# A change to a kernel

A Trainium2 kernel in raw Bass. Each change is traced through the code before it is run; then its result is given, and at the end why.

## The inputs

From the reference program:

~~~python
kernel_name = 'mk_decoder_preln_d2_seqx_r4_6996e3'
~~~

The reference program's inputs, by name, type and shape:

~~~text
x: float32 [32, 128, 256]
ctx_1024: float32 [32, 128, 256]
fside_BxS2_0: float32 [32, 128]
L0_attn_Wq: float32 [256, 256]
L0_attn_bq: float32 [256]
L0_attn_Wk: float32 [256, 256]
L0_attn_bk: float32 [256]
L0_attn_Wv: float32 [256, 256]
L0_attn_bv: float32 [256]
L0_attn_Wo: float32 [256, 256]
L0_attn_bo: float32 [256]
L0_attn_scale: float32 [1]
L0_xattn_Wq_w: float32 [256, 256]
L0_xattn_Wq_b: float32 [256]
L0_xattn_Wk_w: float32 [256, 256]
L0_xattn_Wk_b: float32 [256]
L0_xattn_Wv_w: float32 [256, 256]
L0_xattn_Wv_b: float32 [256]
L0_ffn_router_w: float32 [256, 8]
L0_ffn_router_b: float32 [8]
L0_ffn_expert_w: float32 [8, 256, 256]
L0_ffn_expert_b: float32 [8, 256]
L1_attn_W_qkv: float32 [256, 768]
L1_attn_W_out: float32 [256, 256]
L1_xattn_Wq: float32 [256, 256]
L1_xattn_Wkv: float32 [256, 512]
L1_xattn_Wo: float32 [256, 256]
L1_xattn_q_norm_w: float32 [16]
L1_xattn_k_norm_w: float32 [16]
L1_ffn_clip_x: float32 [1]
L1_ffn_clip_down: float32 [1]
L1_ffn_w_gate: float32 [704, 256]
L1_ffn_w_up: float32 [704, 256]
L1_ffn_w_down: float32 [256, 704]
~~~

## The kernel

This version passes the check below. Parts that the changes do not touch are left out, as marked.

~~~python
import numpy as np
import concourse.bass as bass
from concourse import mybir
from contextlib import ExitStack
F32 = mybir.dt.float32
BF16 = mybir.dt.bfloat16
U32 = mybir.dt.uint32
ALU = mybir.AluOpType
ACT = mybir.ActivationFunctionType
AX = mybir.AxisListType
B, S, D = 32, 128, 256
P = 128
KC = D // P
H, HD = 16, 16
HG = 4
# ... lines 16 to 21 left out
ROUND = 1.5 * 2.0 ** 23
# ... lines 23 to 26 left out
def waits(eng, sem, value):
    if isinstance(value, int) and value <= 0:
        return
    eng.wait_ge(sem, value)
def pipeline(eng, body, depth, turn=2, count=B):
    last = count + depth - 1
    head = 1 + turn if turn > 2 else 2 * turn
    steady = (count - head) // turn * turn
    for t in range(head):
        body(t, t % turn, lambda s, t=t: 0 <= t - s < count)
    with eng.Fori(head, head + steady - turn + 1, turn) as t:
        for i in range(turn):
            body(t + i, (head + i) % turn, lambda s: True)
    for t in range(head + steady, last):
        body(t, t % turn, lambda s, t=t: 0 <= t - s < count)
# ... lines 42 to 49 left out
def seq(x, b):
    if isinstance(b, int):
        return x[:, b, :]
    return x[:, bass.ds(b, 1), :].rearrange("p a d -> p (a d)")
# ... lines 54 to 57 left out
class Norm:
    def __init__(self, ctx, nc, name, sem):
# ... lines 60 to 62 left out
        self.rstd = ctx.enter_context(nc.sbuf_tensor(f"{name}_rstd", [P, 2, 1], F32))
        self.mean_done = sem("mean_done")
        self.eps_added = sem("eps_added")
        self.rstd_done = sem("rstd_done")
def norm_statistics(dve, n, k, x, b, par):
    waits(dve, n.rstd_done, b - 1)
    dve.bn_stats(n.stats[:, par, :], seq(x, b))
    dve.drain()
    dve.bn_aggr(n.mean_var[:, par, :], n.stats[:, par, :]).then_inc(n.mean_done, 1)
def norm_rstd(pool, n, k, b, par):
    pool.wait_ge(n.mean_done, b + 1)
    pool.tensor_tensor(n.var_eps[:, par, :], n.mean_var[:, par, 1:2], k.eps[:, 0:1], ALU.add).then_inc(n.eps_added, 1)
    pool.wait_ge(n.eps_added, b + 1)
# ... lines 76 to 82 stand in the diff
            return ctx.enter_context(nc.sbuf_tensor(f"{name}_{n}", shape, dt))
        def bank(n):
            return ctx.enter_context(nc.psum_tensor(f"{name}_{n}", [P, 512], F32))
        def sem(n):
            sems.append(ctx.enter_context(nc.semaphore(f"{name}_{n}")))
            return sems[-1]
        rotated = rope is not None or batch_rope is not None
        norm = Norm(ctx, nc, name, sem)
        xn = sb("xn", [P, 2, D])
        xn_t = sb("xn_t", [P, 2, KC, S])
        if ctx_t is not None:
            c_t = sb("c_t", [P, 2, KC, S])
# ... lines 95 to 109 stand in the diff
        neg_max = sb("neg_max", [P, 2, HG, 4])
        total = sb("total", [P, 2, HG, 4])
        share = sb("share", [P, 2, HG, 4])
        probs = sb("probs", [P, 2, HG, 4, S])
        probs_t = sb("probs_t", [P, 2, 4, S])
        o_t = sb("o_t", [P, KC, S])
        xv_bank, qk_bank, oo_bank, qkt_bank = map(bank, ("xv_bank", "qk_bank", "oo_bank", "qkt_bank"))
        score_banks = [bank(f"scores{i}") for i in range(2)]
        pt_banks = [bank(f"pt{i}") for i in range(2)]
        xn_tp, v_p = xv_bank[:, 0:D], xv_bank[:, D:2 * D]
        o_tp, out_p = oo_bank[:, 0:D], oo_bank[:, D:2 * D]
        (v_zeroed, xn_done, xn_tp_done, xn_t_done, qk_p_done, v_p_done, v_done, qk_done, cos_done,
         sin_done, rot_done, qkt_p_done, qk_t_done, scores_done, max_done,
         exp_done, share_done, probs_done, pt_p_done, pt_done, pv_done, o_t_done, out_p_done,
         x_biased, x_done) = map(sem, (
             "v_zeroed", "xn_done", "xn_tp_done", "xn_t_done", "qk_p_done", "v_p_done", "v_done",
# ... lines 126 to 131 stand in the diff
            def _(sp):
                def load(b, par):
                    waits(sp, v_p_done, b - 1)
                    src = ctx_t[b] if isinstance(b, int) else \
                        ctx_t[bass.ds(b, 1)].rearrange("a d t -> (a d) t")
                    sp.dma_start(c_t[:, par, :, :], src.rearrange("(c p) t -> p c t", p=P)
                                 ).then_inc(c_loaded[par], 16)
                load(0, 0)
                load(1, 1)
                with sp.Fori(2, B - 1, 2) as t:
                    load(t, 0)
                    load(t + 1, 1)
        @block.tensor
        def _(pe):
            for s, n in loads:
# ... lines 147 to 153 stand in the diff
                                         start=c == 0, stop=c == KC - 1)
                elif rotated:
                    for c in range(KC):
                        pe.matmul(qk_bank[:, 0:D], xn_t[:, par, c, :], w_in[:, c, 0:D],
                                  start=c == 0, stop=c == KC - 1)
                    pe.wait_ge(c_loaded[par], 8 * (b - par) + 16)
                    for c in range(KC):
                        last = pe.matmul(qk_bank[:, D:2 * D], c_t[:, par, c, :], w_in[:, c, D:2 * D],
                                         start=c == 0, stop=c == KC - 1)
                else:
                    for f in range(2 * KC):
                        for c in range(KC):
                            last = pe.matmul(qk_bank[:, f * S:(f + 1) * S],
                                             w_in[:, c, f * P:(f + 1) * P], xn_t[:, par, c, :],
                                             start=c == 0, stop=c == KC - 1)
                last.then_inc(qk_p_done, 1)
                src = xn_t if ctx_t is None else c_t
                for c in range(KC):
                    last = pe.matmul(v_p, src[:, par, c, :], w_in[:, c, 2 * D:3 * D],
                                     start=c == 0, stop=c == KC - 1)
                last.then_inc(v_p_done, 1)
            def scores(b, par, g):
                ring = score_banks[g % 2]
                waits(pe, exp_done, 4 * b + g - 1)
                if g == 0:
                    pe.wait_ge(qk_t_done, b + 1)
                if mask is not None:
                    pe.matmul(ring[:], k.ident_bf[:], mask[:, None, :].broadcast_to([P, 4, S]),
                              start=True, stop=True)
                for j, h in enumerate(group_heads(g)):
                    c, _, half = head_rows(h)
                    strip = slice(32 * g, 32 * g + 32)
                    last = pe.matmul(ring[:, j * S:(j + 1) * S], q_t[strip, par, c, :],
                                     k_t[strip, par, half, c, :], start=mask is None,
                                     stop=True, skip_group_check=mask is not None)
# ... lines 189 to 201 stand in the diff
                for j, h in enumerate(group_heads(g)):
                    c, _, half = head_rows(h)
                    last = pe.matmul(o_tp[32 * g:32 * g + 32, c * S:(c + 1) * S], v[:, vbuf, h, :],
                                     probs_t[:, g % 2, j, :], start=half == 0, stop=half == 1,
# ... lines 206 to 221 stand in the diff
                    pe.wait_ge(xn_done, b + 1)
                    waits(pe, v_done, b)
                    for c in range(KC):
# ... lines 225 to 368 stand in the diff
                    waits(act, pt_p_done, 4 * b - 4)
                for j in range(4):
                    last = act.activation(probs[:, par, g, j, :], score_banks[g % 2][:, j * S:(j + 1) * S],
                                          ACT.Exp, bias=neg_max[:, par, g, j:j + 1],
# ... lines 373 to 392 stand in the diff
                    b = t - 1
                    act.wait_ge(xn_tp_done, b + 1)
# ... lines 395 to 435 stand in the diff
                    src = qk[:].rearrange("p (a h f d) -> p a h f d", a=2, h=H, f=2)
                    for f in range(2):
                        last = pool.tensor_tensor(dst[:, :, :, f, :], src[:, :, :, 1 - f, :],
                                                  sin[:, :, f, :][:, :, None, :].broadcast_to(
                                                      [P, 2, H, HD // 2]), ALU.mult)
                    last.then_inc(sin_done, 1)
                if live(1) and out_bias is not None:
                    b = t - 1
                    pool.wait_ge(xn_done, b + 1)
                    pool.tensor_tensor(seq(x, b), seq(x, b), out_bias[:], ALU.add
# ... lines 446 to 452 stand in the diff
    with ExitStack() as ctx:
        sems = []
        def sb(n, shape, dt=F32):
            return ctx.enter_context(nc.sbuf_tensor(f"{name}_{n}", shape, dt))
        def bank(n):
            return ctx.enter_context(nc.psum_tensor(f"{name}_{n}", [P, 512], F32))
        def sem(n):
            sems.append(ctx.enter_context(nc.semaphore(f"{name}_{n}")))
            return sems[-1]
        norm = Norm(ctx, nc, name, sem)
# ... lines 463 to 465 left out
        q_t = sb("q_t", [P, 2, KC, S])
        k_t = sb("k_t", [P, 2, KC, S])
        v = sb("v", [P, 4, D])
        neg_max = sb("neg_max", [P, 2, 1])
        total = sb("total", [P, 2, 1])
        share = sb("share", [P, 4, 1])
        probs = sb("probs", [P, 2, S])
        probs_t = sb("probs_t", [P, 2, S])
# ... lines 474 to 476 left out
        c_loaded = [sem(f"c_loaded{i}") for i in range(2)]
        (xn_done, xn_tp_done, xn_t_done, q_p_done, k_p_done, v_p_done, v_done, q_t_done, k_t_done,
         scores_done, max_done, exp_done, share_done, pt_p_done, pt_done, out_p_done, x_done) = map(
             sem, ("xn_done", "xn_tp_done", "xn_t_done", "q_p_done", "k_p_done", "v_p_done", "v_done",
                   "q_t_done", "k_t_done", "scores_done", "max_done", "exp_done", "share_done",
                   "pt_p_done", "pt_done", "out_p_done", "x_done"))
        blocks = ctx.enter_context(ExitStack())
        block = blocks.enter_context(nc.Block())
        @block.sync
        def _(sp):
            def load(b, par):
                waits(sp, k_p_done, b - 1)
                src = ctx_t[b] if isinstance(b, int) else \
# ... lines 490 to 498 left out
        def _(pe):
            for s, n in loads:
                pe.wait_ge(s, n)
            def body(t, phase, live):
# ... lines 503 to 520 left out
                if live(3):
                    b = t - 3
                    pe.wait_ge(exp_done, b + 1)
                    waits(pe, pt_done, b)
                    pe.transpose(pt_bank[:, 0:S], probs[:, other, :], k.ident[:]).then_inc(pt_p_done, 1)
                if live(1):
                    b = t - 1
                    pe.wait_ge(c_loaded[other], 8 * (b - other) + 16)
                    waits(pe, v_done, b)
# ... lines 530 to 532 left out
                    last.then_inc(v_p_done, 1)
# ... lines 534 to 547 left out
                if live(3):
                    b = t - 3
                    pe.wait_ge(pt_done, b + 1)
                    pe.wait_ge(v_done, b + 1)
                    waits(pe, x_done, b)
                    pe.matmul(out_bank[:, 0:D], probs_t[:, other, :], v[:, (phase - 3) % 4, :],
                              start=True, stop=True).then_inc(out_p_done, 1)
            pipeline(pe, body, 4, 4)
        @block.vector
        def _(dve):
            def body(t, phase, live):
# ... lines 559 to 565 left out
                if live(3):
                    b = t - 3
                    dve.wait_ge(pt_p_done, b + 1)
                    waits(dve, out_p_done, b - 1)
                    dve.tensor_copy(probs_t[:, other, :], pt_bank[:, 0:S]).then_inc(pt_done, 1)
                if live(0):
                    norm_statistics(dve, norm, k, x, t, par)
                if live(1):
                    b = t - 1
                    dve.wait_ge(v_p_done, b + 1)
                    waits(dve, out_p_done, b - 3)
                    dve.tensor_tensor(v[:, (phase - 1) % 4, :], v_bank[:, 0:D], v_bias[:],
                                      ALU.add).then_inc(v_done, 1)
# ... lines 579 to 584 left out
                if live(0):
                    dve.wait_ge(norm.rstd_done, t + 1)
# ... lines 587 to 602 left out
        def _(act):
            def body(t, phase, live):
# ... lines 605 to 611 left out
                if live(2):
# ... lines 613 to 616 left out
                    act.activation(probs[:, par, :], score_bank[:, 0:S], ACT.Exp,
                                   bias=neg_max[:, par, :], accum_out=total[:, par, :]
# ... lines 619 to 639 left out
        def sb(n, shape, dt=F32):
            return ctx.enter_context(nc.sbuf_tensor(f"{name}_{n}", shape, dt))
        def bank(n):
            return ctx.enter_context(nc.psum_tensor(f"{name}_{n}", [P, 512], F32))
        def sem(n):
            sems.append(ctx.enter_context(nc.semaphore(f"{name}_{n}")))
            return sems[-1]
        norm = Norm(ctx, nc, name, sem)
# ... lines 648 to 653 left out
        neg_max = sb("neg_max", [P, 2, 1])
        powers = sb("powers", [P, 2, E])
        total = sb("total", [P, 2, 1])
# ... lines 657 to 668 left out
        blocks = ctx.enter_context(ExitStack())
# ... lines 670 to 793 left out
UT = U * S
# ... lines 795 to 798 left out
def quantised_ffn(nc, name, x, k, w_gate, w_up, w_down, clips, out, loads):
    with ExitStack() as ctx:
        def sb(n, shape, dt=F32, c=ctx):
            return c.enter_context(nc.sbuf_tensor(f"{name}_{n}", shape, dt))
        def bank(n, c, dt=F32):
            return c.enter_context(nc.psum_tensor(f"{name}_{n}", [P, 2048 // (4 if dt == F32 else 2)], dt))
        def sem(n):
            return ctx.enter_context(nc.semaphore(f"{name}_{n}"))
# ... lines 807 to 846 left out
            exps = sb("exps", [P, 2], F32, part)
# ... lines 848 to 957 left out
        with ExitStack() as part:
# ... lines 959 to 1023 left out
            def _(dve):
                dve.memset(hidden_max[:], 0.0).then_inc(zeroed, 1)
                dve.wait_ge(zeroed, 1)
                def body(t, par, live):
                    if live(0):
                        waits(dve, x_ints_done, t)
                        dve.tensor_scalar(rounded[:], unit(xn_all, t), act_inverse[:, 0:1], ROUND,
                                          ALU.mult, ALU.add).then_inc(scaled, 1)
# ... lines 1032 to 1036 left out
                        dve.tensor_scalar(x_ints[:, par, :, :].rearrange("p s d -> p (s d)"),
                                          rounded[:], -ROUND, None, ALU.add).then_inc(x_ints_done, 1)
                    if live(2):
                        u = t - 2
                        for i in range(IC):
                            n = IC * u + i
                            r = rows(i)
                            if isinstance(u, int):
                                dst = hidden[0:r, u, i * UT:(i + 1) * UT]
                                peak = hidden_max[0:r, n:n + 1]
                            else:
                                dst = hidden[0:r, bass.ds(u, 1), i * UT:(i + 1) * UT].rearrange(
# ... lines 1049 to 1052 left out
                            dve.scalar_tensor_tensor(dst, up_banks[i % 2][0:r, :],
                                                     up_scale[0:r, i:i + 1], silu[0:r, i % 2, :],
                                                     ALU.mult, ALU.mult).then_inc(hidden_done, 1)
# ... lines 1056 to 1061 left out
                dve.tensor_scalar(act_scale[:, 1:2], max_bank[:, P:P + 1], sig[:, 1:2], 1.0 / QMAX,
                                  ALU.mult, ALU.mult).then_inc(sc, 1)
                dve.wait_ge(sc, 1)
                dve.reciprocal(act_inverse[:, 1:2], act_scale[:, 1:2])
                dve.tensor_scalar(down_row[:], down_row[:], act_scale[:, 1:2], None, ALU.mult
                                  ).then_inc(sc, 1)
                dve.wait_ge(sc, 2)
        with ExitStack() as part:
# ... lines 1070 to 1073 left out
            h_scaled, h_clipped, h_ints_done, down_done, addend_done, x_done = map(sem, (
                "h_scaled", "h_clipped", "h_ints_done", "down_done", "addend_done", "x_done"))
            stored = [sem(f"stored{i}") for i in range(UNITS)]
# ... lines 1077 to 1080 left out
            def _(dve):
                def body(t, par, live):
                    if live(0):
                        waits(dve, h_ints_done, 2 * t)
                        for i, (r, lo, hi) in enumerate(parts):
                            src = hidden[0:r, t, lo:hi] if isinstance(t, int) else \
                                hidden[0:r, bass.ds(t, 1), lo:hi].rearrange("p a n -> p (a n)")
                            dve.tensor_scalar(h_round[0:r, lo:hi], src, act_inverse[0:r, 1:2], ROUND,
                                              ALU.mult, ALU.add).then_inc(h_scaled, 1)
# ... lines 1090 to 1094 left out
                    if live(1):
                        u = t - 1
                        for s in range(U):
                            n = U * u + s
                            dve.wait_ge(down_done, n + 1)
                            waits(dve, x_done, n - 1)
                            dve.tensor_tensor(addend[:, s % 2, :], out_banks[s][:, 0:D], down_row[:],
                                              ALU.mult).then_inc(addend_done, 1)
                pipeline(dve, body, 2, 2, UNITS)
            @block.scalar
            def _(act):
                def body(t, par, live):
                    if live(0):
                        waits(act, down_done, U * (t - 1))
                        for i, (r, lo, hi) in enumerate(parts):
                            act.wait_ge(h_clipped, 2 * t + i + 1)
                            act.activation(h_ints[0:r, par, lo:hi], h_round[0:r, lo:hi], ACT.Copy,
                                           bias=-ROUND).then_inc(h_ints_done, 1)
# ... lines 1113 to 1126 left out
            def _(pool):
                def body(t, par, live):
                    for s in range(U):
                        n = U * t + s
                        pool.wait_ge(addend_done, n + 1)
                        pool.tensor_tensor(seq(x, n), seq(x, n), addend[:, s % 2, :], ALU.add
                                           ).then_inc(x_done, 1)
                pipeline(pool, body, 1, 2, UNITS)
            @block.sync
            def _(sp):
                for u in range(UNITS):
                    sp.wait_ge(x_done, U * (u + 1))
# ... lines 1139 to 1144 left out
def decoder(nc, a, out):
    with ExitStack() as ctx:
        def sb(n, shape, dt=F32, c=ctx):
            return c.enter_context(nc.sbuf_tensor(n, shape, dt))
        def sem(n):
            return ctx.enter_context(nc.semaphore(n))
        x = sb("x_all", [P, B, D])
        k = Constants()
        k.ident = sb("ident", [P, P])
        k.ident_bf = sb("ident_bf", [P, P], BF16)
        k.ones = sb("ones", [P, P])
        k.minus_half = sb("minus_half", [P, 2 * H])
        k.even_rows = sb("even_rows", [P, 1])
        k.odd_rows = sb("odd_rows", [P, 1])
        k.eps = sb("eps", [P, 1])
        k.rms_eps = sb("rms_eps", [P, 2 * H])
# ... lines 1161 to 1167 stand in the diff
                return sb(n, shape, dt, early)
            causal = big("causal", [P, S], BF16)
            window = big("window", [P, S], BF16)
            l0_rope = big("l0_rope", [P, 4 * HD])
            l1_rope = big("l1_rope", [P, B, 4 * HD])
            weights, loaded = {}, {}
            for n, shape in (("L0_attn_w_in", [P, KC, 3 * D]), ("L0_attn_w_out", [P, KC, D]),
                             ("L0_xattn_w_in", [P, KC, 3 * D]), ("L0_router", [P, KC, E]),
                             ("L0_experts", [P, KC, E * D]), ("L1_attn_w_in", [P, KC, 3 * D]),
# ... lines 1177 to 1179 left out
                loaded[n] = (sem(f"{n}_loaded"), 16)
# ... lines 1181 to 1187 left out
            with ExitStack() as part:
                causal_f = sb("causal_f", [P, S], F32, part)
                window_f = sb("window_f", [P, S], F32, part)
                scale = sb("l0_scale", [P, 1], F32, part)
# ... lines 1192 to 1199 left out
                small = [sem(f"small{i}") for i in range(17)]
                sin_angle, cos_angle, sin_done, chain = map(sem, ("sin_angle", "cos_angle",
# ... lines 1202 to 1217 left out
                row_loads = [sem(f"row{i}") for i in range(4)]
                @block.sync
                def _(sp):
                    for n in ("L0_attn_w_in", "L0_attn_w_out"):
                        sp.dma_start(weights[n][:], a[n].rearrange("(c p) n -> p c n", p=P)
                                     ).then_inc(loaded[n][0], 16)
                    sp.dma_start(x[:, 0:4, :], a["x"][0:4].rearrange("b t d -> t b d")
                                 ).then_inc(x_loaded[0], 16)
                    for i, (n, row) in enumerate(rows_of.items()):
                        sp.dma_start(row[:], spread(a[n], row.shape[1])).then_inc(row_loads[i], 16)
                    sp.dma_start(x[:, 4:B, :], a["x"][4:B].rearrange("b t d -> t b d")
                                 ).then_inc(x_loaded[1], 16)
                    for n in list(weights)[2:]:
                        src = a[n].rearrange("(c p) n -> p c n", p=P)
                        sp.dma_start(weights[n][:], src).then_inc(loaded[n][0], 16)
                @block.scalar
                def _(act):
                    for i, (dst, src) in enumerate(smalls):
                        act.dma_start(dst, src).then_inc(small[i], 16)
                    act.wait_ge(sin_angle, 1)
                    act.activation(sine[:], angle[:], ACT.Sin).then_inc(sin_done, 1)
                    act.wait_ge(cos_angle, 1)
                    act.activation(cosine[:], turns[:], ACT.Sin).then_inc(sin_done, 1)
                @block.vector
                def _(dve):
# ... lines 1243 to 1278 left out
                    dve.wait_ge(sin_done, 2)
                    step(dve.tensor_scalar(minus_sine[:], sine[:], -1.0, None, ALU.mult))
                    half = HD // 2
                    for which in range(2):
                        for f in range(2):
                            w = norm_w[:, which, f * half:(f + 1) * half]
                            v = norm_w[:, which, (1 - f) * half:(2 - f) * half]
                            at = which * HD + f * half
                            dve.tensor_tensor(l1_rope[:, :, at:at + half], cosine[:],
                                              w[:, None, :].broadcast_to([P, B, half]), ALU.mult)
                            last = dve.tensor_tensor(
                                l1_rope[:, :, 2 * HD + at:2 * HD + at + half],
# ... lines 1291 to 1303 stand in the diff
                    expert_bias, [loaded["L0_router"], loaded["L0_experts"]])
            heads_attention(nc, "l1a", x, k, w["L1_attn_w_in"], w["L1_attn_w_out"], mask=window,
                            scale=HD ** -0.5,
                            loads=[loaded["L1_attn_w_in"], loaded["L1_attn_w_out"]])
            heads_attention(nc, "l1x", x, k, w["L1_xattn_w_in"], w["L1_xattn_w_out"],
                            batch_rope=l1_rope, ctx_t=a["ctx_t"],
                            loads=[loaded["L1_xattn_w_in"], loaded["L1_xattn_w_out"]])
        quantised_ffn(nc, "l1f", x, k, a["w_gate"], a["w_up"], a["w_down"], clips, out, [])
PI_PARTS = [6.28125, float(np.float32(0.0019350051879882812)),
            float(TWO_PI - 6.28125 - np.float32(0.0019350051879882812))]
PI_BELOW = float(np.nextafter(np.float32(np.pi), np.float32(0)))
def constants():
    half = HD // 2
    freq = (10000.0 ** (-np.arange(0, HD, 2, dtype=np.float32) / np.float32(HD))).astype(np.float32)
    angle = (np.arange(S, dtype=np.float32)[:, None] * freq).astype(np.float32).astype(np.float64)
    cos, sin = np.cos(angle), np.sin(angle)
    rope = np.concatenate([cos, cos, cos, cos, -sin, sin, -sin, sin], 1).astype(np.float32)
# ... lines 1321 to 1372 left out
~~~

## The check

Each version is built for the chip and then run in the instruction-level simulator with its race detector on. The run must end, and the outputs must be finite and agree with the reference within bounds. A version can fail by a data race, a semaphore race, a deadlock, NaN or inf, wrong values, a read of memory that it has not written, or a refusal by the build. The simulator fills memory that was never written with NaN and refuses most reads of bytes that still belong to an earlier tile. The race detector takes semaphore waits and drains, with what follows from them, as order. Queue order serves between TensorE's matmuls and transposes, except in the row-tile case below; on another engine it does not order a compute instruction's write after an earlier compute instruction's read, whatever the distance. It also counts as data races, when nothing orders them, two engines on one PSUM bank and 32-partition quadrant, reads included; two matmuls from different row tiles of one tiling mode into one bank and quadrant; and two Pool instructions in which different Q7 cores both read or both write the same 16 partitions, the cores being counted from each operand's start partition. A wait on an engine's compute instruction covers its earlier compute instructions. Most reads of SBUF or PSUM bytes last written under another tensor's name are refused, padding included.

## Change 1, to the kernel above

~~~diff
--- before.py
+++ after.py
@@ -76,7 +76,10 @@
     pool.tensor_tensor(n.rstd[:, par, :], n.var_eps[:, par, :], k.minus_half[:, 0:1],
                        ALU.pow).then_inc(n.rstd_done, 1)
 def heads_attention(nc, name, x, k, w_in, w_out, qkv_bias=None, out_bias=None, mask=None,
-                    rope=None, batch_rope=None, ctx_t=None, scale=1.0, loads=()):
+                    rope=None, batch_rope=None, ctx_t=None, scale=1.0, loads=(),
+                    x_arrives={}):
+    SC = 2 if batch_rope is None else 3
+    WV, OUT = SC + 1, SC + 2
     with ExitStack() as ctx:
         sems = []
         def sb(n, shape, dt=F32):
@@ -95,15 +98,15 @@
             c_loaded = [sem(f"c_loaded{i}") for i in range(2)]
         if rotated:
             qk = sb("qk", [P, 2 * D])
-            by_cos = sb("by_cos", [P, 2 * D])
+            by_cos = sb("by_cos", [P, 2, 2 * D])
             by_sin = sb("by_sin", [P, 2 * D])
             qk_rot = sb("qk_rot", [P, 2, 2 * D])
         if batch_rope is not None:
             squares = sb("squares", [P, 2 * D])
             sum_sq = sb("sum_sq", [P, 2 * H])
-            rms = sb("rms", [P, 2 * H])
-            squared, summed, rms_eps, rms_done, rms_used = map(
-                sem, ("squared", "summed", "rms_eps", "rms_done", "rms_used"))
+            rms = sb("rms", [P, 2, 2 * H])
+            squared, summed, rms_eps, rms_done, turned = map(
+                sem, ("squared", "summed", "rms_eps", "rms_done", "turned"))
         q_t = sb("q_t", [P, 2, KC, S])
         k_t = sb("k_t", [P, 2, 2, KC, S])
         v = sb("v", [P, 4, H, 2 * HD])
@@ -126,6 +129,16 @@
              "qk_done", "cos_done", "sin_done", "rot_done", "qkt_p_done", "qk_t_done", "scores_done", "max_done", "exp_done", "share_done", "probs_done",
              "pt_p_done", "pt_done", "pv_done", "o_t_done", "out_p_done", "x_biased", "x_done"))
         blocks = ctx.enter_context(ExitStack())
+        copied = (pt_done, sem("pt_done_by_act"))
+        def pt_copied(b, g):
+            return copied[g % 2], 2 * b + g // 2 + 1
+        blocks = ctx.enter_context(ExitStack())
+        act_copies = qkv_bias is None
+        copied_by_act = sem("copied_by_act")
+        def pt_copied(b, g):
+            if act_copies and g == HG - 1:
+                return copied_by_act, b + 1
+            return pt_done, (HG - act_copies) * b + g + 1
         block = blocks.enter_context(nc.Block())
         if ctx_t is not None:
             @block.sync
@@ -147,7 +160,8 @@
                 pe.wait_ge(s, n)
             def project(b, par):
                 pe.wait_ge(xn_t_done, b + 1)
-                waits(pe, qk_done if rotated else qk_t_done, b)
+                waits(pe, qk_t_done if not rotated else squared if batch_rope is not None else
+                      qk_done, b)
                 if rotated and ctx_t is None:
                     for c in range(KC):
                         last = pe.matmul(qk_bank[:], xn_t[:, par, c, :], w_in[:, c, 0:2 * D],
@@ -189,13 +203,13 @@
                 last.then_inc(scores_done, 1)
             def probs_transposed(b, par, g):
                 pe.wait_ge(probs_done, 4 * b + g + 1)
-                waits(pe, pt_done, 4 * b + g - 1)
+                waits(pe, *(pt_copied(b, g - 2) if g >= 2 else pt_copied(b - 1, g + 2)))
                 for j in range(4):
                     last = pe.transpose(pt_banks[g % 2][:, j * S:(j + 1) * S],
                                         probs[:, par, g, j, :], k.ident[:])
                 last.then_inc(pt_p_done, 1)
             def weighted_values(b, vbuf, g):
-                pe.wait_ge(pt_done, 4 * b + g + 1)
+                pe.wait_ge(*pt_copied(b, g))
                 if g == 0:
                     waits(pe, x_done, b)
                     pe.wait_ge(v_done, b + 1)
@@ -206,16 +220,15 @@
                                      skip_group_check=True)
                 last.then_inc(pv_done, 1)
             def body(t, phase, live):
-                par = phase % 2
-                other = 1 - par
-                if live(2):
-                    b = t - 2
+                par, other, sc, wv = phase % 2, (phase - 1) % 2, (phase - SC) % 2, (phase - WV) % 2
+                if live(SC):
+                    b = t - SC
                     if rotated:
                         pe.wait_ge(rot_done, b + 1)
                         waits(pe, qk_t_done, b)
                         for f in range(2 * KC):
                             last = pe.transpose(qkt_bank[:, f * S:(f + 1) * S],
-                                                qk_rot[:, par, f * P:(f + 1) * P], k.ident[:])
+                                                qk_rot[:, sc, f * P:(f + 1) * P], k.ident[:])
                         last.then_inc(qkt_p_done, 1)
                 if live(1):
                     b = t - 1
@@ -225,144 +238,151 @@
                         last = pe.transpose(xn_tp[:, c * S:(c + 1) * S],
                                             xn[:, other, c * P:(c + 1) * P], k.ident[:])
                     last.then_inc(xn_tp_done, 1)
-                if live(3):
-                    probs_transposed(t - 3, other, 0)
-                    probs_transposed(t - 3, other, 1)
-                if live(2):
-                    scores(t - 2, par, 0)
-                    scores(t - 2, par, 1)
-                if live(1):
-                    project(t - 1, other)
-                vbuf = (phase - 3) % 4
-                for g in range(HG):
-                    if live(3):
-                        weighted_values(t - 3, vbuf, g)
-                        if g < 2:
-                            probs_transposed(t - 3, other, g + 2)
-                    if live(2) and g < 2:
-                        scores(t - 2, par, g + 2)
-                if live(3):
-                    b = t - 3
+                if live(WV):
+                    probs_transposed(t - WV, wv, 0)
+                    probs_transposed(t - WV, wv, 1)
+                if live(OUT):
+                    b = t - OUT
                     pe.wait_ge(o_t_done, b + 1)
                     for c in range(KC):
                         last = pe.matmul(out_p, o_t[:, c, :], w_out[:, c, :],
                                          start=c == 0, stop=c == KC - 1)
                     last.then_inc(out_p_done, 1)
-            pipeline(pe, body, 4, 4)
+                if live(SC):
+                    scores(t - SC, sc, 0)
+                    scores(t - SC, sc, 1)
+                if live(1):
+                    project(t - 1, other)
+                vbuf = (phase - WV) % 4
+                for g in range(HG):
+                    if live(WV):
+                        weighted_values(t - WV, vbuf, g)
+                        if g < 2:
+                            probs_transposed(t - WV, wv, g + 2)
+                    if live(SC) and g < 2:
+                        scores(t - SC, sc, g + 2)
+            pipeline(pe, body, OUT + 1, 4)
         @block.vector
         def _(dve):
             dve.memset(v[:], 0.0).then_inc(v_zeroed, 1)
             dve.wait_ge(v_zeroed, 1)
             def body(t, phase, live):
-                par = phase % 2
-                other = 1 - par
+                par, other, sc, wv = phase % 2, (phase - 1) % 2, (phase - SC) % 2, (phase - WV) % 2
                 def head_max(g):
-                    b = t - 2
+                    b = t - SC
                     dve.wait_ge(scores_done, 4 * b + g + 1)
                     waits(dve, exp_done, 4 * b + g - 7)
-                    dve.tensor_reduce(neg_max[:, par, g, :],
+                    dve.tensor_reduce(neg_max[:, sc, g, :],
                                       score_banks[g % 2][:].rearrange("p (j s) -> p j s", j=4),
                                       axis=AX.X, op=ALU.max, negate=True).then_inc(max_done, 1)
                 def normalise(g):
-                    b = t - 2
+                    b = t - SC
                     dve.wait_ge(exp_done, 4 * b + g + 1)
-                    dve.reciprocal(share[:, par, g, :], total[:, par, g, :]).then_inc(share_done, 1)
+                    dve.reciprocal(share[:, sc, g, :], total[:, sc, g, :]).then_inc(share_done, 1)
                     dve.wait_ge(share_done, 4 * b + g + 1)
-                    dve.tensor_tensor(probs[:, par, g, :, :], probs[:, par, g, :, :],
-                                      share[:, par, g, :, None].broadcast_to([P, 4, S]),
+                    dve.tensor_tensor(probs[:, sc, g, :, :], probs[:, sc, g, :, :],
+                                      share[:, sc, g, :, None].broadcast_to([P, 4, S]),
                                       ALU.mult).then_inc(probs_done, 1)
                 def copy_pt(g):
-                    b = t - 3
+                    b = t - WV
                     dve.wait_ge(pt_p_done, 4 * b + g + 1)
                     waits(dve, pv_done, 4 * b + g - 1)
                     dve.tensor_copy(probs_t[:, g % 2, :, :].rearrange("p j s -> p (j s)"),
                                     pt_banks[g % 2][:]).then_inc(pt_done, 1)
-                if live(3):
+                if live(WV):
                     copy_pt(0)
-                    copy_pt(1)
-                if live(2):
+                if live(OUT):
+                    b = t - OUT
+                    dve.wait_ge(out_p_done, b + 1)
+                    if out_bias is not None:
+                        dve.wait_ge(x_biased, b + 1)
+                    dve.tensor_tensor(seq(x, b), out_p, seq(x, b), ALU.add).then_inc(x_done, 1)
+                if live(SC):
                     head_max(0)
                     head_max(1)
+                if live(2) and batch_rope is not None:
+                    b = t - 2
+                    dve.wait_ge(rms_done, b + 1)
+                    dve.wait_ge(turned, b + 1)
+                    waits(dve, qkt_p_done, b - 1)
+                    dve.tensor_tensor(qk_rot[:, par, :].rearrange("p (h d) -> p h d", d=HD),
+                                      by_cos[:, par, :].rearrange("p (h d) -> p h d", d=HD),
+                                      rms[:, par, :, None].broadcast_to([P, 2 * H, HD]),
+                                      ALU.mult).then_inc(rot_done, 1)
+                if live(SC):
+                    normalise(0)
+                    normalise(1)
+                if live(0):
+                    if isinstance(t, int) and t in x_arrives:
+                        dve.wait_ge(x_arrives[t], 16)
+                    norm_statistics(dve, norm, k, x, t, par)
                 if live(1):
                     b = t - 1
+                    if qkv_bias is not None:
+                        dve.wait_ge(v_p_done, b + 1)
+                        waits(dve, pv_done, 4 * b - 12)
+                        bias = qkv_bias[:, 2 * D:3 * D].rearrange("p (h d) -> p h d", d=HD)
+                        for half in range(2):
+                            last = dve.tensor_tensor(
+                                v[:, (phase - 1) % 4, half:H:2, half * HD:(half + 1) * HD],
+                                v_p.rearrange("p (h d) -> p h d", d=HD)[:, half:H:2, :],
+                                bias[:, half:H:2, :], ALU.add)
+                        last.then_inc(v_done, 1)
+                if live(1) and rotated:
+                    b = t - 1
+                    if batch_rope is None:
+                        dve.wait_ge(qk_p_done, b + 1)
+                        waits(dve, sin_done, b)
+                        dve.tensor_tensor(qk[:], qk_bank[:], qkv_bias[:, 0:2 * D],
+                                          ALU.add).then_inc(qk_done, 1)
+                    tab = rope if batch_rope is None else seq(batch_rope, b)
+                    dve.wait_ge(qk_done, b + 1)
+                    cos = tab[:, 0:2 * HD].rearrange("p (a d) -> p a d", a=2)
+                    dve.tensor_tensor(by_cos[:, other, :].rearrange("p (a h d) -> p a h d", a=2, h=H),
+                                      qk[:].rearrange("p (a h d) -> p a h d", a=2, h=H),
+                                      cos[:, :, None, :].broadcast_to([P, 2, H, HD]),
+                                      ALU.mult).then_inc(cos_done, 1)
                     if batch_rope is not None:
                         dve.wait_ge(squared, b + 1)
                         waits(dve, rms_done, b)
                         dve.tensor_reduce(sum_sq[:], squares[:].rearrange("p (h d) -> p h d", d=HD),
                                           axis=AX.X, op=ALU.add).then_inc(summed, 1)
-                    dve.wait_ge(v_p_done, b + 1)
-                    waits(dve, pv_done, 4 * b - 12)
-                    vbuf = (phase - 1) % 4
-                    for half in range(2):
-                        dst = v[:, vbuf, half:H:2, half * HD:(half + 1) * HD]
-                        src = v_p.rearrange("p (h d) -> p h d", d=HD)[:, half:H:2, :]
-                        if qkv_bias is None:
-                            last = dve.tensor_copy(dst, src)
-                        else:
-                            bias = qkv_bias[:, 2 * D:3 * D].rearrange("p (h d) -> p h d", d=HD)
-                            last = dve.tensor_tensor(dst, src, bias[:, half:H:2, :], ALU.add)
-                    last.then_inc(v_done, 1)
-                    if rotated:
-                        dve.wait_ge(qk_p_done, b + 1)
-                        waits(dve, cos_done, b)
-                        waits(dve, sin_done, b)
-                        if batch_rope is not None:
-                            dve.wait_ge(rms_done, b + 1)
-                            dve.tensor_tensor(qk[:].rearrange("p (h d) -> p h d", d=HD),
-                                              qk_bank[:].rearrange("p (h d) -> p h d", d=HD),
-                                              rms[:, :, None].broadcast_to([P, 2 * H, HD]),
-                                              ALU.mult).then_inc(qk_done, 1)
-                            tab = seq(batch_rope, b)
-                        else:
-                            dve.tensor_tensor(qk[:], qk_bank[:], qkv_bias[:, 0:2 * D],
-                                              ALU.add).then_inc(qk_done, 1)
-                            tab = rope
-                        dve.wait_ge(qk_done, b + 1)
-                        waits(dve, rot_done, b)
-                        cos = tab[:, 0:2 * HD].rearrange("p (a d) -> p a d", a=2)
-                        dve.tensor_tensor(by_cos[:].rearrange("p (a h d) -> p a h d", a=2, h=H),
-                                          qk[:].rearrange("p (a h d) -> p a h d", a=2, h=H),
-                                          cos[:, :, None, :].broadcast_to([P, 2, H, HD]),
-                                          ALU.mult).then_inc(cos_done, 1)
-                if live(2):
-                    normalise(0)
-                    normalise(1)
+                if live(WV):
+                    copy_pt(2)
+                if live(SC):
                     head_max(2)
-                    head_max(3)
-                if live(3):
-                    copy_pt(2)
-                    copy_pt(3)
-                if live(0):
-                    norm_statistics(dve, norm, k, x, t, par)
                 if live(1) and rotated:
                     b = t - 1
                     dve.wait_ge(sin_done, b + 1)
                     dve.wait_ge(cos_done, b + 1)
-                    waits(dve, qkt_p_done, b - 1)
-                    dve.tensor_tensor(qk_rot[:, other, :], by_cos[:], by_sin[:],
-                                      ALU.add).then_inc(rot_done, 1)
+                    if batch_rope is None:
+                        waits(dve, qkt_p_done, b - 1)
+                        dve.tensor_tensor(qk_rot[:, other, :], by_cos[:, other, :], by_sin[:],
+                                          ALU.add).then_inc(rot_done, 1)
+                    else:
+                        dve.tensor_tensor(by_cos[:, other, :], by_cos[:, other, :], by_sin[:], ALU.add
+                                          ).then_inc(turned, 1)
                 if live(0):
                     dve.wait_ge(norm.rstd_done, t + 1)
                     waits(dve, xn_tp_done, t - 1)
                     dve.tensor_scalar(xn[:, par, :], seq(x, t), norm.mean_var[:, par, 0:1],
                                       norm.rstd[:, par, :], ALU.subtract, ALU.mult
                                       ).then_inc(xn_done, 1)
-                if live(2):
+                if live(SC):
+                    head_max(3)
+                if live(SC):
                     normalise(2)
                     normalise(3)
-                if live(3):
-                    b = t - 3
-                    dve.wait_ge(out_p_done, b + 1)
-                    if out_bias is not None:
-                        dve.wait_ge(x_biased, b + 1)
-                    dve.tensor_tensor(seq(x, b), out_p, seq(x, b), ALU.add).then_inc(x_done, 1)
-            for s, n in k.x_chunks:
-                dve.wait_ge(s, n)
-            pipeline(dve, body, 4, 4)
+            pipeline(dve, body, OUT + 1, 4)
         @block.scalar
         def _(act):
+            def copy_pt(b, g):
+                act.wait_ge(pt_p_done, 4 * b + g + 1)
+                waits(act, pv_done, 4 * b + g - 1)
+                act.activation(probs_t[:, 1, :, :].rearrange("p j s -> p (j s)"), pt_banks[1][:],
+                               ACT.Copy).then_inc(copied[1], 1)
             def exps(t, par, g):
-                b = t - 2
+                b = t - SC
                 act.wait_ge(max_done, 4 * b + g + 1)
                 waits(act, probs_done, 4 * b + g - 7)
                 if g == 0:
@@ -373,20 +393,19 @@
                                           accum_out=total[:, par, g, j:j + 1])
                 last.then_inc(exp_done, 1)
             def body(t, phase, live):
-                par = phase % 2
-                other = 1 - par
-                if live(2):
-                    b = t - 2
+                par, other, sc, wv = phase % 2, (phase - 1) % 2, (phase - SC) % 2, (phase - WV) % 2
+                if live(SC):
+                    b = t - SC
                     src = qkt_bank if rotated else qk_bank
                     if rotated:
                         act.wait_ge(qkt_p_done, b + 1)
                     else:
                         act.wait_ge(qk_p_done, b + 1)
                     waits(act, scores_done, 4 * b - 4)
-                    act.activation(q_t[:, par, :, :].rearrange("p c t -> p (c t)"), src[:, 0:2 * S],
+                    act.activation(q_t[:, sc, :, :].rearrange("p c t -> p (c t)"), src[:, 0:2 * S],
                                    ACT.Copy, scale=scale)
                     for half, kept in enumerate((k.even_rows, k.odd_rows)):
-                        last = act.activation(k_t[:, par, half, :, :].rearrange("p c t -> p (c t)"),
+                        last = act.activation(k_t[:, sc, half, :, :].rearrange("p c t -> p (c t)"),
                                               src[:, 2 * S:4 * S], ACT.Copy, scale=kept[:, 0:1])
                     last.then_inc(qk_t_done, 1)
                 if live(1):
@@ -395,41 +414,49 @@
                     waits(act, v_p_done, b - 1)
                     act.activation(xn_t[:, other, :, :].rearrange("p c t -> p (c t)"), xn_tp,
                                    ACT.Copy).then_inc(xn_t_done, 1)
-                if live(2):
-                    exps(t, par, 0)
-                    exps(t, par, 1)
+                if live(WV):
+                    copy_pt(t - WV, 1)
+                if live(SC):
+                    exps(t, sc, 0)
+                    exps(t, sc, 1)
                 if live(1) and batch_rope is not None:
                     b = t - 1
                     act.wait_ge(qk_p_done, b + 1)
+                    waits(act, sin_done, b)
+                    waits(act, cos_done, b)
+                    act.activation(qk[:], qk_bank[:], ACT.Copy).then_inc(qk_done, 1)
                     waits(act, summed, b)
                     act.activation(squares[:], qk_bank[:], ACT.Square).then_inc(squared, 1)
-                if live(2):
-                    exps(t, par, 2)
-                    exps(t, par, 3)
-                if live(3):
-                    b = t - 3
+                if live(1) and qkv_bias is None:
+                    b = t - 1
+                    act.wait_ge(v_p_done, b + 1)
+                    waits(act, pv_done, 4 * b - 12)
+                    for half in range(2):
+                        last = act.activation(
+                            v[:, (phase - 1) % 4, half:H:2, half * HD:(half + 1) * HD],
+                            v_p.rearrange("p (h d) -> p h d", d=HD)[:, half:H:2, :], ACT.Copy)
+                    last.then_inc(v_done, 1)
+                if live(SC):
+                    exps(t, sc, 2)
+                if live(WV):
+                    copy_pt(t - WV, 3)
+                if live(SC):
+                    exps(t, sc, 3)
+                if live(WV):
+                    b = t - WV
                     act.wait_ge(pv_done, 4 * b + 4)
                     waits(act, out_p_done, b)
                     act.activation(o_t[:].rearrange("p c t -> p (c t)"), o_tp,
                                    ACT.Copy).then_inc(o_t_done, 1)
-            pipeline(act, body, 4, 4)
+            pipeline(act, body, OUT + 1, 4)
         @block.gpsimd
         def _(pool):
             def body(t, phase, live):
-                par = phase % 2
-                if live(1) and batch_rope is not None:
-                    b = t - 1
-                    pool.wait_ge(summed, b + 1)
-                    waits(pool, qk_done, b)
-                    pool.tensor_tensor(sum_sq[:], sum_sq[:], k.rms_eps[:], ALU.add
-                                       ).then_inc(rms_eps, 1)
-                    pool.wait_ge(rms_eps, b + 1)
-                    pool.tensor_tensor(rms[:], sum_sq[:], k.minus_half[:, 0:2 * H],
-                                       ALU.pow).then_inc(rms_done, 1)
+                par, other, sc, wv = phase % 2, (phase - 1) % 2, (phase - SC) % 2, (phase - WV) % 2
                 if live(1) and rotated:
                     b = t - 1
                     pool.wait_ge(qk_done, b + 1)
-                    waits(pool, rot_done, b)
+                    waits(pool, rot_done if batch_rope is None else turned, b)
                     tab = rope if batch_rope is None else seq(batch_rope, b)
                     sin = tab[:, 2 * HD:4 * HD].rearrange("p (a f d) -> p a f d", a=2, f=2)
                     dst = by_sin[:].rearrange("p (a h f d) -> p a h f d", a=2, h=H, f=2)
@@ -446,7 +473,16 @@
                                        ).then_inc(x_biased, 1)
                 if live(0):
                     norm_rstd(pool, norm, k, t, par)
-            pipeline(pool, body, 4, 4)
+                if live(1) and batch_rope is not None:
+                    b = t - 1
+                    pool.wait_ge(summed, b + 1)
+                    waits(pool, rot_done, b - 1)
+                    pool.tensor_tensor(sum_sq[:], sum_sq[:], k.rms_eps[:], ALU.add
+                                       ).then_inc(rms_eps, 1)
+                    pool.wait_ge(rms_eps, b + 1)
+                    pool.tensor_tensor(rms[:, other, :], sum_sq[:], k.minus_half[:, 0:2 * H],
+                                       ALU.pow).then_inc(rms_done, 1)
+            pipeline(pool, body, OUT + 1, 4)
         blocks.close()
         clear(nc, sems)
 def context_attention(nc, name, x, k, w_in, q_bias, k_bias, v_bias, ctx_t, loads):
@@ -1161,7 +1197,6 @@
         k.iota = sb("iota", [P, E])
         clips = sb("clips", [P, 2])
         x_loaded = [sem("x_loaded0"), sem("x_loaded1")]
-        k.x_chunks = []
         k.constants_done = sem("constants_done")
         with ExitStack() as early:
             def big(n, shape, dt=F32):
@@ -1291,13 +1326,12 @@
                                 (minus_sine, sine)[f][:],
                                 v[:, None, :].broadcast_to([P, B, half]), ALU.mult)
                     last.then_inc(k.constants_done, 1)
-            k.x_chunks = [(s, 16) for s in x_loaded]
             w = weights
             heads_attention(nc, "l0a", x, k, w["L0_attn_w_in"], w["L0_attn_w_out"],
                             qkv_bias=rows_of["L0_attn_bias"], out_bias=rows_of["L0_attn_bo"],
                             mask=causal, rope=l0_rope,
-                            loads=[loaded["L0_attn_w_in"], loaded["L0_attn_w_out"]])
-            k.x_chunks = []
+                            loads=[loaded["L0_attn_w_in"], loaded["L0_attn_w_out"]],
+                            x_arrives={0: x_loaded[0], 4: x_loaded[1]})
             context_attention(nc, "l0x", x, k, w["L0_xattn_w_in"], l0_xattn_bq, l0_xattn_bk,
                               rows_of["L0_xattn_bv"], a["ctx_t"], [loaded["L0_xattn_w_in"]])
             experts(nc, "l0f", x, k, w["L0_router"], rows_of["L0_router_b"], w["L0_experts"],
~~~

### Trace

1. Hunks in order.
- Signature: `x_arrives`, `SC`, `WV`, `OUT` (2, 3, 4 without `batch_rope`; 3, 4, 5 with it).
- Buffers: `by_cos` and `rms` get two slots; `rms_used` becomes `turned`.
- Semaphores: `copied`, `pt_done_by_act`, `act_copies`, `copied_by_act`, two definitions of `pt_copied`, a second `blocks`.
- PE `project`: other waits for `qk_bank`.
- PE `probs_transposed` and `weighted_values`: wait through `pt_copied`.
- PE body: stages move, `out_p` goes one trip later, depth is `OUT + 1`.
- DVE: `copy_pt` only for g = 0 and 2; residual add moved; rotation reworked; `x_arrives` waits.
- ACT: a `copy_pt` for g = 1 and 3 into `probs_t[:, 1]`; `v` copies for the bias-free calls and a `qk` copy for the call with `batch_rope`.
- Pool: rms moved to the end; `turned` wait.
- `decoder`: `k.x_chunks` removed, `x_arrives={0: ..., 4: ...}` for l0a.

2. Names. The second `def pt_copied` rebinds the first before the PE closures run, so only the second counts. For l0a, `qkv_bias` is given, so `act_copies` is False and `pt_copied(b, g)` is `pt_done, 4*b + g + 1`. The extra `blocks` leaves an empty stack in `ctx`, which is harmless. `(HG - act_copies)` is 4 - False = 4, a legal integer.

3. Who increments these? `pt_done` has one increment site, DVE's `copy_pt`, called with 0 and 2: two per batch. ACT's `copy_pt` increments `copied[1]`, which is `pt_done_by_act`. No printed line waits on `pt_done_by_act`, and none increments `copied_by_act`. PE expects four `pt_done` per batch. What happens on the first trip has to be run by hand.

4. Pipeline for l0a: depth 5, turn 4, count 32; head = 5, steady = 27 // 4 * 4 = 24, the tail is t = 29..35. Both t = 0 and t = 4 are Python ints, so `t in x_arrives` fires for both. Batch 0 needs chunk 0 and batch 4 needs chunk 1. Pool's bias add waits on `xn_done`, which follows DVE's wait.

5. Trips 0 to 2. At t = 1, `project(0)`, the `qk` sum, cos, sin and `qk_rot` of b = 0 run. Does the removed `waits(dve, cos_done, b)` expose `qk`? The later `dve.wait_ge(cos_done, b + 1)` of the previous trip covers the old read by cos. Does the removed `rot_done` wait expose `by_cos`? Slot b % 2 was last read by the rotation of b - 2; `waits(dve, sin_done, b)` implies Pool's sin of b - 1, which waited `rot_done >= b - 1`. That closes it. `by_sin` is still held by Pool's `rot_done` wait for l0a.

6. At t = 2, `scores(0, ...)` run and DVE gives `probs_done` up to 4. ACT's `exps` and DVE's `head_max` and `normalise` of b = 0 interleave as before: `head_max(2)` needs `scores_done >= 3`, and `scores(0, 2)` needs `exp_done >= 1`. There is no cycle. `project(1)` waits for `qk_done >= 1`, given by t = 1 work.

7. Trip t = 3, PE side. `qk_rot` of b = 1 and `xn` of b = 2 are transposed. `probs_transposed(0, 0)` takes `pt_copied(-1, 2)`, value -1, skipped; `probs_transposed(0, 1)` takes value 0, skipped. `pt_p_done` becomes 2. `live(OUT)` is false. `scores(1, 0)`, `scores(1, 1)` and `project(2)` follow.

8. Still t = 3, g = 0. `weighted_values(0, .., 0)` waits `pt_done >= 1`, given by DVE `copy_pt(0)`. `pv_done` is 1. `probs_transposed(0, .., 2)` waits `pt_copied(0, 0)`, again 1; `pt_p_done` is 3. Then `scores(1, 2)`.

9. g = 1. `weighted_values` waits `pt_done >= 2`. DVE reaches `copy_pt(2)` after `normalise(0)`, `normalise(1)`, statistics, v and cos; it waits `pt_p_done >= 3` and `pv_done >= 1`, both met, so `pt_done` becomes 2. Is the read of `probs_t[:, 1]` ordered after ACT's copy of g = 1? ACT issues that copy before `exps(t, sc, 0)` of b = 1, and DVE's `normalise(0)` waited `exp_done >= 5` before `copy_pt(2)`. A wait on that exp covers ACT's earlier copy, so the order reaches PE by way of `pt_done` = 2. The same chain covers PE's rewrite of `pt_banks[1]` in `probs_transposed(0, .., 3)`, whose wait is `pt_copied(0, 1)`, 2. `pt_p_done` becomes 4, `pv_done` 2. The suspected race on this trip is therefore ordered.

10. g = 2. `weighted_values(0, .., 2)` waits `pt_copied(0, 2)`: `pt_done >= 3`. Only 2 increments exist for batch 0. The next is DVE's `copy_pt(0)` for b = 1, at t = 4, whose first line waits `pt_p_done >= 4*1 + 0 + 1 = 5`. `pt_p_done` stands at 4, and the fifth would come from PE's `probs_transposed(1, .., 0)` on trip 4, behind the blocked wait on PE's own stream. Cycle: PE waits for DVE, DVE waits for PE.

11. Can anything else free it? DVE finishes trip 3 (`head_max(3)` has `scores(1, 3)`, issued in g = 1), then blocks at `copy_pt(0)`. ACT does `copy_pt(0, 3)` since `pt_p_done` is 4 and `pv_done` >= 2, finishes `exps(.., 3)`, then waits `pv_done >= 4` for `o_t`, where `pv_done` is 2. Pool raises none of these. No other line increments `pt_done`. The stop does not depend on timing.

12. Remaining places. PSUM: `xn_tp` and `v_p` share a bank, held by `waits(pe, v_done, b)` and `xn_t_done`; `oo_bank` is held by `waits(pe, x_done, b)` before new values and by `o_t_done` before `out_p`. ACT reads PSUM and writes SBUF, which is legal. `by_cos` grows by 2 KiB; the total cannot be formed from printed lines.

13. The bias-free call l1a would be worse: g = 3 waits on `copied_by_act`, never incremented. It lies after l0a and is not reached. The `turned` chain of l1x likewise. Whether a left-out line still uses `k.x_chunks` is not visible.

14. Weighing: the hang at `weighted_values` for batch 0, group 2 in l0a is certain on every schedule, and the earlier accesses checked are ordered. The forecast is that the run will deadlock with PE waiting for `pt_done >= 3` at 2. A race reported earlier is the lesser possibility.

Verdict before the run: it deadlocks (chance of passing: 2 in 100).

### Result

The version deadlocked.

~~~text
DeadlockException: Deadlock detected!
simulate(): machine quiescent with 38 timeline(s) still parked — deadlock:
  Core 0: DVE waits for PE, PE waits for DVE.
  The program has branches, so an instruction said to be still to come may never run.
  Core 0: DVE is stuck at I-1443 (EventSemaphore, just before kernel.py:290): l0a_pt_p_done (Sem158) is 4 and must be >= 5. PE I-319 (Matmult, kernel
~~~

## Trying a fix

Step 10 found it: `l0a_pt_p_done` at 4, needing 5, is DVE's `copy_pt(0)` for batch 1, while PE needs `pt_done >= 3`. The second `pt_copied` set it off. The repair can restore `copied`'s per-engine counts; the message is cut inside DVE's line, where it names PE I-319.

~~~diff
--- before.py
+++ after.py
@@ -133,11 +133,4 @@
         def pt_copied(b, g):
             return copied[g % 2], 2 * b + g // 2 + 1
-        blocks = ctx.enter_context(ExitStack())
-        act_copies = qkv_bias is None
-        copied_by_act = sem("copied_by_act")
-        def pt_copied(b, g):
-            if act_copies and g == HG - 1:
-                return copied_by_act, b + 1
-            return pt_done, (HG - act_copies) * b + g + 1
         block = blocks.enter_context(nc.Block())
         if ctx_t is not None:
~~~

Groups 0 and 2 now wait for `pt_done` at 2b + 1 and 2b + 2, groups 1 and 3 for `pt_done_by_act` at the same values, matching two increments per engine and batch in all three calls. For batch -1 the values are 0 and skipped. One semaphore fewer is used. Traced by hand, the `turned` and `squared` chains and the six-trip depth hold. Later trips were never run, so a hidden race or a left-out line remains the risk. Chance of passing: 88 in 100.

The patched version passed the check.

The run confirms that the counts now match and that all three calls finish with correct values; the patched version was not run on a chip. The patch cures the fault: PE now waits for ACT's copies of groups 1 and 3 on the semaphore that ACT increments, and these are waits that the split needs. It gives up the `act_copies` scheme, while the split of the copies between DVE and ACT stays. The spare `blocks` also went, which no run tested alone.

## Why change 1 failed

The deciding rule comes from the code: a wait must not exceed what its increments can reach without the waiting engine moving on, and a helper's name means its last binding when the closures run. Before the change DVE copied all four groups of a batch, so four increments of one semaphore met the waits for `4 * b + g + 1`. A chip would hang too; the Trainium skill's page on debugging hangs lists unsatisfiable semaphore waits as a usual cause.

The trace in hindsight. The forecast was right. Steps 3 and 10 decided it.

Step 13 is right that g = 3 in l1a waits on `copied_by_act`, which is never incremented, but it is false that l1a would be worse for it. With `act_copies` True, the wait for the other groups is `3 * b + g + 1`, so group 2 of batch 0 already needs `pt_done` 3 against 2. By that count l1a would stop at the same group as l0a and not reach group 3; it was not run in the failing version. The patched version has neither wait.

Step 13's doubt about a left-out use of `k.x_chunks` is settled: the patched version keeps that removal and passes. Its `turned` chain of l1x was not traced there; the patched version ran it without an error.

To carry over. When a change splits one stage's work between two engines, with a helper that maps each item to a semaphore and a value, check which definition of the helper is bound last, and count the increments per trip of each semaphore it returns against the values it asks for.
